# A change to a kernel

A Trainium2 kernel in raw Bass. Each change is traced through the code before it is run; then its result is given, and at the end why.

## The inputs

The reference program's inputs, by name, type and shape:

~~~text
x: float32 [8, 256, 128]
ctx_1024: float32 [8, 256, 128]
L0_xattn_Wq: float32 [128, 128]
L0_xattn_bq: float32 [128]
L0_xattn_Wk: float32 [128, 128]
L0_xattn_bk: float32 [128]
L0_xattn_Wv: float32 [128, 128]
L0_xattn_bv: float32 [128]
L0_xattn_Wo: float32 [128, 128]
L0_xattn_bo: float32 [128]
L0_ffn_gate_w: float32 [15, 128]
L0_ffn_fc1_w: float32 [15, 256, 128]
L0_ffn_fc1_b: float32 [15, 256]
L0_ffn_geglu_mult: float32 [15, 128]
L0_ffn_fc2_w: float32 [15, 128, 128]
L0_ffn_fc2_b: float32 [15, 128]
L0_ffn_s_fc1_w: float32 [512, 128]
L0_ffn_s_fc1_b: float32 [512]
L0_ffn_s_geglu_mult: float32 [256]
L0_ffn_s_fc2_w: float32 [128, 256]
L0_ffn_s_fc2_b: float32 [128]
~~~

## The kernel

This version passes the check below. Parts that the changes do not touch are left out, as marked.

~~~python
from contextlib import ExitStack
import numpy as np
import concourse.bass as bass
from concourse import mybir
F32 = mybir.dt.float32
BF16 = mybir.dt.bfloat16
I32 = mybir.dt.int32
U32 = mybir.dt.uint32
ACT = mybir.ActivationFunctionType
ALU = mybir.AluOpType
AX = mybir.AxisListType
P = 128
BATCHES, SEQ, D = 8, 256, 128
HEADS = 16
HD = D // HEADS
QT = SEQ // P
TILES = BATCHES * QT
E, TOPK, F, FS = 15, 3, 128, 256
SHARED = FS // F
EA = E + SHARED
SCALE = float(HD) ** -0.5
# ... lines 22 to 27 left out
T = BATCHES * SEQ
ROW = D + 2
REGION = T + P
UNIT = REGION // P
UNROLL = 4
SLOT_TILES = -(-(T * TOPK // P + E - 1) // UNROLL) * UNROLL
# ... lines 34 to 40 stand in the diff
K_ROWS = [(0, 0, 1), (1, 0, 1), (2, 0, 1), (3, 1, 1), (4, 1, 1), (5, 2, 1)]
QX_ROWS = [(0, 0, 2), (2, 0, 1)]
KX_ROWS = [(0, 0, 1), (1, 0, 1), (2, 1, 1)]
M_ROW = 6 * HD
S_SLOTS = [(0, 2), (2, 4), (4, 6), (6, 8), (8, 10), (10, 11), (11, 12)] + [(12, 12)] * 5
class Batch:
    def __init__(self, c, turn=None):
        self.c, self.turn = c, turn
    def __add__(self, n):
        return Batch(self.c + n, self.turn)
    @property
    def real(self):
        return 0 <= self.c < BATCHES
    @property
    def par(self):
        return self.c % 2
    def val(self, per, k):
        v = per * self.c + k
        return v if self.turn is None else self.turn * (2 * per) + v
    def half(self, per, k):
        v = per * (self.c // 2) + k
        return v if self.turn is None else self.turn * per + v
    def tile(self, width):
        v = self.c * width
        return v if self.turn is None else self.turn * (2 * width) + v
def steps(eng, step):
    for c in range(-3, 1):
        step(Batch(c))
    with eng.Fori(0, 2) as turn:
        step(Batch(1, turn))
# ... lines 71 to 76 stand in the diff
    with ExitStack() as ctx:
        def sb(name, shape, dt=F32):
            return ctx.enter_context(nc.sbuf_tensor(name, shape, dt))
        def ps(name):
            return ctx.enter_context(nc.psum_tensor(name, [P, BANK], F32))
        def sem(name):
# ... lines 83 to 85 left out
        o_bank = [ps("o_bank0"), ps("o_bank1")]
        m_bank = [ps("m_bank0"), ps("m_bank1")]
        parts_dram = nc.dram_tensor("parts_dram", [2, 2, 3, P, SEQ], BF16).ap()
        slots_dram = nc.dram_tensor("slots_dram", [(E + 1) * REGION, ROW], F32).ap()
        y_dram = nc.dram_tensor("y_dram", [TOPK * T, D], F32).ap()
        ident = sb("ident", [P, P])
# ... lines 92 to 106 left out
        w1 = sb("w1", [D, EA, 2 * F])
        b1 = sb("b1", [F, EA, 2])
        w2 = sb("w2", [F, EA, D])
        mult = sb("mult", [F, EA])
        b1_row = sb("b1_row", [P, E + 1, 2 * F])
        b2_row = sb("b2_row", [P, E + 1, D])
        before = sb("before", [P, P], BF16)
# ... lines 114 to 117 left out
        full = sb("full", [P, SEQ // HEADS])
        tile_no = sb("tile_no", [P, SLOT_TILES])
        own = sb("own", [P, 1])
        pad_rows = sb("pad_rows", [P, ROW])
# ... lines 122 to 216 left out
        def within(m, first, n, w):
            flat = m[:].rearrange("p h t -> p (h t)").bitcast(F32)
            return flat[:, first:first + n * w].rearrange("p (n w) -> p n w", w=w)
        lmax = sb("lmax", [P, TILES])
# ... lines 221 to 232 left out
        to_slot = sb("to_slot", [P, TILES, TOPK], I32)
        picked = sb("picked", [P, TILES, TOPK, E])
        weight = sb("weight", [P, TILES, TOPK])
# ... lines 236 to 239 left out
        ends = sb("ends", [E, 1])
        passed = sb("passed", [E, 2, SLOT_TILES], BF16)
        tile_e = sb("tile_e", [P, SLOT_TILES], I32)
        tile_row = sb("tile_row", [P, SLOT_TILES])
        tile_row_i = sb("tile_row_i", [P, SLOT_TILES], I32)
        slot_row = sb("slot_row", [P, SLOT_TILES])
        pad_at = sb("pad_at", [P, 16], I32)
        gelu = within(qy[0], 0, 4, SEQ)
        act_ = within(qy[0], 4 * SEQ, 4, SEQ)
        slots = within(qy[1], 0, UNROLL, ROW)
        hb = within(qy[1], UNROLL * ROW, UNROLL, 2 * F)
        sxT = within(ky[0], 0, UNROLL, P)
        ge = within(ky[0], UNROLL * P, UNROLL, F)
        ae = within(ky[0], 2 * UNROLL * P, UNROLL, F)
# ... lines 254 to 261 stand in the diff
        less_max = sem("less_max")
        exp_gate = sem("exp_gate")
        w2_scaled = sem("w2_scaled")
        iotas = sem("iotas")
        mask_ready = sem("mask_ready")
        ranked = sem("ranked")
# ... lines 268 to 281 left out
        slot_in = [sem(f"slot_in{u}") for u in range(UNROLL)]
        x_turned = sem("x_turned")
        sxT_evac = sem("sxT_evac")
        h_done = sem("h_done")
        hb_ready = sem("hb_ready")
        ge_done = sem("ge_done")
        a_done = sem("a_done")
        aT_done = sem("aT_done")
        aT_evac = sem("aT_evac")
        y_done = sem("y_done")
        home_step = sem("home_step")
        y_ready = sem("y_ready")
        y_taken = sem("y_taken")
        scattered = [sem(f"scattered{u}") for u in range(UNROLL)]
# ... lines 296 to 298 left out
        h_bank = s_bank + t_bank
        y_all = [m[:].rearrange("p h t -> p (h t)").bitcast(F32).rearrange("p (t d) -> p t d", d=D)
                 for m in (qx[0], kx[0], qx[1])]
        def reg_values(src, engine, top, why):
            return nc.values_load_multi_w_load_instructions(src, engines=[engine], min_val=0, max_val=top,
                                                            skip_runtime_bounds_check_because=why)[1]
        def rows(dram, par, which, first, n):
            return dram[par, which, first:first + n].rearrange("r (d h) t -> (r d) (h t)", h=HEADS)
        block = ctx.enter_context(nc.Block())
        @block.sync
        def _(sp):
# ... lines 310 to 325 left out
            def load(dst, which, table, par, done):
                for row, first, n in table:
                    sp.dma_start(dst[row * HD:(row + n) * HD].rearrange("p h t -> p (h t)"),
                                 rows(parts_dram, par, which, first, n)).then_inc(done, 16)
            def step(b):
                if (b + 1).real:
                    c, par = b + 1, (b + 1).par
                    if (b + -1).real:
                        sp.wait_ge(t_done, (b + -1).val(GROUPS, GROUPS))
                    else:
                        sp.wait_ge(y_zeroed, 4)
                    sp.wait_ge(parts_out[par], c.half(48, 48))
                    load(qy[par], 0, Q_ROWS, par, y_load[par])
                    load(ky[par], 1, K_ROWS, par, y_load[par])
                if (b + 3).real:
                    if (b + 1).real:
                        sp.wait_ge(v_done, (b + 1).val(1, 1))
                    sp.dma_start(ctxT[(b + 3).par][:], ins["ctxT"][:, bass.ds((b + 3).tile(SEQ), SEQ)]
                                 ).then_inc(ctx_in[(b + 3).par], 16)
                if (b + 2).real:
                    c, par = b + 2, (b + 2).par
                    sp.wait_ge(hi_ready, c.val(1, 1))
                    store_part(par, 0)
                    sp.wait_ge(mid_ready, c.val(1, 1))
                    store_part(par, 1)
                    sp.wait_ge(parts_out[par], c.half(48, 32))
                    if not b.real:
                        sp.wait_ge(x_zeroed, 4)
                    load(qx[par], 0, QX_ROWS, par, x_load[par])
                    load(kx[par], 1, KX_ROWS, par, x_load[par])
                    sp.wait_ge(lo_ready, c.val(1, 1))
                    store_part(par, 2)
                if b.c == -1:
                    sp.dma_start(w1[:], ins["w1T"]).then_inc(ffn_w_in, 16)
                    sp.dma_start(w2[:], ins["w2T"]).then_inc(ffn_w_in, 16)
                    sp.dma_start(b1[:], ins["b1"]).then_inc(ffn_w_in, 16)
                    sp.dma_start(mult[:], ins["mult"]).then_inc(ffn_w_in, 16)
                    sp.dma_start(b1_row[:].rearrange("p e f -> p (e f)"),
                                 ins["b1_row"].partition_broadcast(P)).then_inc(ffn_w_in, 16)
                    sp.dma_start(b2_row[:].rearrange("p e f -> p (e f)"),
                                 ins["b2_row"].partition_broadcast(P)).then_inc(ffn_w_in, 16)
            steps(sp, step)
            sp.wait_ge(iotas, IOTAS)
            sp.dma_start(slots_dram[E * REGION:E * REGION + P, :], pad_rows[:]).then_inc(padded, 16)
            sp.wait_ge(tables_ready, TABLES)
            at = reg_values(pad_at[0:1, 0:E], mybir.EngineType.SP, E * REGION, "a region has room for its rows")
            for e in range(E):
# ... lines 373 to 387 stand in the diff
                for k in range(TOPK):
                    sp.dma_start(y_all[k][:, c * n:(c + 1) * n, :], y_v[k, :, c * n:(c + 1) * n, :]).then_inc(y_in[c], 16)
            out_v = out.rearrange("b (j p) d -> p (b j) d", p=P)
            for c in range(CHUNKS):
                sp.wait_ge(combined, (c + 1) * n * TOPK)
                sp.dma_start(out_v[:, c * n:(c + 1) * n, :], x1_all[:, c * n:(c + 1) * n, :]).then_inc(out_done, 16)
            sp.wait_ge(out_done, 16 * CHUNKS)
        @block.tensor
        def _(pe):
            mm = nc.tensor.matmul
            def s_group(b, g):
# ... lines 399 to 409 left out
                mm(view[:, :, keys - P:], identb[:], mask_s[:, None, :].to_broadcast([P, len(heads), P]),
                   start=True, stop=True)
                for k, h in enumerate(heads):
                    last = mm(view[:, k, :], qx[b.par][:, h, tile * P:(tile + 1) * P], kx[b.par][:, h, 0:keys],
                              start=False, stop=True, skip_group_check=True)
                last.then_inc(s_done, 1)
            def t_group(b, g):
# ... lines 417 to 431 left out
                mm(view[:, :, 0:P], identb[:], mask_t[:, None, :].to_broadcast([P, len(heads), P]),
# ... lines 433 to 460 left out
            def qk_proj(b):
# ... lines 462 to 466 left out
                mm(m_bank[1][:, SEQ:2 * SEQ], wk[:], ctxT[b.par][:], start=True, stop=True).then_inc(qk_done, 1)
# ... lines 468 to 527 left out
            def step(b):
                for slot in range(GROUPS):
                    if (b + 1).real:
                        for g in range(*S_SLOTS[slot]):
                            s_group(b + 1, g)
                    if b.real:
                        t_group(b, slot)
                    if slot == 0 and (b + 2).real:
                        xn_transposes(b + 2)
                    if slot == 2 and (b + 2).real:
                        qk_proj(b + 2)
                    if slot == 3 and (b + -1).real:
                        o_transposes(b + -1)
                    if slot == 4 and (b + 1).real:
                        v_proj(b + 1)
                    if slot == 6 and (b + -1).real:
                        on_transposes(b + -1)
                    if slot == 8 and (b + -1).real:
                        out_proj(b + -1)
                    if slot == 9 and (b + 1).real:
                        m_transposes(b + 1)
                    if slot == 10 and (b + -1).real:
                        x1n_transposes(b + -1)
                    if slot == 11 and (b + -1).real:
                        gate_logits(b + -1)
                    if slot == 1 and (b + -1).real:
                        av_burst(b + -1, BURSTS - 1)
                    if slot % 2 and slot >= 3 and b.real:
                        av_burst(b, (slot - 3) // 2)
            steps(pe, step)
            def rank(r):
                t0, t1 = ROUNDS[r]
                view = m_bank[0][:, 0:(t1 - t0) * E].rearrange("p (t e) -> p t e", e=E)
                pe.wait_ge(mask_ready, r + 1)
                last = mm(view, before[:], mask_e[:, t0:t1, :], start=True, stop=True)
                for t in range(t1 - 1):
                    lo = max(t + 1, t0)
                    last = mm(view[:, lo - t0:, :], ones[:], mask_e[:, t:t + 1, :].to_broadcast([P, t1 - lo, E]),
# ... lines 566 to 569 left out
            for t in range(TILES):
                mm(m_bank[1][0:E, 0:16], mask_e[:, t, :], ones[:, 0:16], start=(t == 0), stop=(t == TILES - 1))
            for t in range(TILES):
                last = mm(m_bank[1][:, 16:16 + E], ones[:], mask_e[:, t, :], start=False, stop=True,
# ... lines 574 to 576 left out
            mm(o_bank[0][0:E, 0:16], upto[0:E, 0:E], n_tiles_b[:].to_broadcast([E, 16]), start=True, stop=True
               ).then_inc(ends_done, 1)
            pe.wait_ge(passed_ready, 1)
            mm(o_bank[1][:, 0:2 * SLOT_TILES], ones[0:E, :], passed[:].rearrange("p a j -> p (a j)"),
# ... lines 581 to 584 left out
            with pe.Fori(0, BATCHES // 2) as i:
                for k in range(2):
                    xc = x1nT_all[:, bass.ds((2 * i + k) * SEQ, SEQ)]
                    for h in range(SHARED):
                        n = 2 * k + h
                        pe.wait_ge(sh_a, 4 * i + 1)
                        mm(h_bank[n][:, 0:SEQ], w1[:, E + h, 0:F], xc, start=True, stop=True)
                        mm(h_bank[n][:, SEQ:], w1[:, E + h, F:], xc, start=True, stop=True).then_inc(sh_h_done, 1)
                for k in range(2):
                    pe.wait_ge(sh_a, 4 * i + 2 * k + 3)
                    pe.wait_ge(sh_added, 2 * i + k + 1)
                    for t in range(QT):
                        yb = o_bank[k][:, t * P:(t + 1) * P]
                        mm(yb, ones32[:], b2_row[0:1, E, :], start=True, stop=False)
                        for h in range(SHARED):
                            last = mm(yb, act_[:, 2 * k + h, t * P:(t + 1) * P], w2[:, E + h, :],
# ... lines 601 to 634 stand in the diff
            def step(b):
                for slot in range(GROUPS):
                    if b.real:
                        g = slot
                        act.wait_ge(t_done, b.val(GROUPS, g + 1))
                        if g >= 4:
                            act.wait_ge(av_done, b.val(BURSTS, (g - 4) // 2 + 1))
                        elif (b + -1).real:
# ... lines 643 to 645 left out
                    if slot == 0 and (b + 2).real:
# ... lines 647 to 649 left out
                        nc.scalar.activation(xnT[:], m_bank[0][:, 0:SEQ], ACT.Identity).then_inc(xnT_evac, 1)
                    if slot == 2 and (b + 2).real:
# ... lines 652 to 654 left out
                        for k, bias in enumerate((bq, bk)):
                            nc.scalar.activation(qk32[:, k, :], m_bank[1][:, k * SEQ:(k + 1) * SEQ], ACT.Identity,
                                                 bias=bias[:]).then_inc(qk_evac, 1)
                    if slot == 2 and (b + -1).real:
                        act.wait_ge(av_done, (b + -1).val(BURSTS, BURSTS))
                        nc.scalar.activation(o_sb[:], o_bank[(b + -1).par][:], ACT.Identity).then_inc(o_evac, 1)
                    if slot == 6 and (b + -1).real:
                        act.wait_ge(onT_done, (b + -1).val(1, 1))
                        nc.scalar.activation(onT[:], m_bank[0][:, 0:SEQ], ACT.Identity).then_inc(onT_evac, 1)
                    if slot == 9 and (b + 1).real:
# ... lines 665 to 667 left out
                        nc.scalar.activation(mT[:], m_bank[0][:].bitcast(BF16)[0:3 * HEADS, 0:SEQ],
                                             ACT.Identity).then_inc(mT_evac, 1)
# ... lines 670 to 676 left out
                    if slot == 10 and (b + -1).real:
                        act.wait_ge(x1nT_done, (b + -1).val(1, 1))
                        for dst in (x1nT[:], x1nT_all[:, bass.ds((b + -1).tile(SEQ), SEQ)]):
                            nc.scalar.activation(dst, m_bank[1][:, 0:SEQ], ACT.Identity).then_inc(x1nT_evac, 1)
                        nc.scalar.activation(rows_all[:, bass.ds((b + -1).tile(QT), QT), 0:D], x1n[:],
                                             ACT.Identity).then_inc(x1n_saved, 1)
            steps(act, step)
            for r, (t0, t1) in enumerate(ROUNDS):
                act.wait_ge(less_max, r + 1)
                nc.scalar.activation(probs_e[:, t0:t1, 0:E], probs_e[:, t0:t1, 0:E], ACT.Exp).then_inc(exp_gate, 1)
            act.wait_ge(ffn_w_in, 16 * 6)
            with act.Fori(0, BATCHES // 2) as i:
                for n in range(4):
                    act.wait_ge(sh_h_done, 4 * i + n + 1)
# ... lines 691 to 716 stand in the diff
            for i in range(2):
                flat = ky[i][:].rearrange("p h t -> p (h t)").bitcast(F32)
                nc.vector.memset(flat, 0.0).then_inc(ky_zero, 1)
                dve.wait_ge(ky_zero, i + 1)
                nc.vector.memset(flat[32:64], ones_pair).then_inc(y_zeroed, 1)
            nc.vector.memset(probs_e[:], -1.0).then_inc(ky_zero, 1)
# ... lines 723 to 742 left out
            def tiles_of(arr, b):
                return [arr[:, bass.ds(b.tile(QT) + t, 1), :].rearrange("p o d -> p (o d)") for t in range(QT)]
            def step(b):
                for slot in range(GROUPS):
# ... lines 747 to 755 left out
                    if slot == 4 and (b + -1).real:
                        c = b + -1
                        dve.wait_ge(oT_done, c.val(1, 1))
                        view = m_bank[0][:].rearrange("p (g w) -> p g w", w=32)
                        nc.vector.reciprocal(rden[:], view[:, :, 2 * HD:4 * HD:HD]).then_inc(recip_done, 1)
                        dve.wait_ge(recip_done, c.val(1, 1))
                        nc.vector.tensor_tensor(
                            on[:].rearrange("p t (g i d) -> p (t g) i d", i=2, d=HD),
                            view[:, :, 0:2 * HD].rearrange("p g (i d) -> p g i d", d=HD),
                            rden[:, :, :, None].to_broadcast([P, QT * 8, 2, HD]), ALU.mult).then_inc(norm_done, 1)
                    if slot == 5 and (b + 1).real:
# ... lines 767 to 772 left out
                        for i in range(2):
                            nc.vector.tensor_tensor(
# ... lines 775 to 777 left out
                                ALU.add).then_inc(v_evac, 1)
# ... lines 779 to 782 left out
                    if slot == 7 and (b + 3).real:
                        c = b + 3
                        first = (x_in, 16) if c.c == 0 else (x_rest_in, 16)
                        layer_norm_stats(tiles_of(x_all, c), stats1, mv1, ln1_stats, ln1_mv, c, first)
                    if slot == 8 and (b + 3).real:
# ... lines 788 to 791 left out
                        for t, src in enumerate(tiles_of(x_all, c)):
                            nc.vector.tensor_scalar(xn[:, t, :], src, mv1[:, t, 0:1], rstd1[:, t:t + 1],
                                                    ALU.subtract, ALU.mult).then_inc(xn_ready, 1)
                    if slot == 9 and (b + -1).real:
# ... lines 796 to 798 left out
                        nc.vector.tensor_tensor(
                            x1_all[:, bass.ds(c.tile(QT), QT), :], m_bank[1][:, 0:QT * D].rearrange("p (t d) -> p t d", d=D),
                            x_all[:, bass.ds(c.tile(QT), QT), :], ALU.add).then_inc(x1_ready, 1)
                        layer_norm_stats(tiles_of(x1_all, c), stats2, mv2, ln2_stats, ln2_mv, c,
                                         (x1_ready, c.val(1, 1)))
                    if slot == 10 and (b + -1).real:
# ... lines 805 to 808 left out
                        for t, src in enumerate(tiles_of(x1_all, c)):
                            nc.vector.tensor_scalar(x1n[:, t, :], src, mv2[:, t, 0:1], rstd2[:, t:t + 1],
                                                    ALU.subtract, ALU.mult).then_inc(x1n_ready, 1)
# ... lines 812 to 823 left out
            def choose(r):
# ... lines 825 to 832 left out
                nc.vector.tensor_tensor(pe_, lg, wide(lmax), ALU.subtract).then_inc(less_max, 1)
# ... lines 834 to 849 left out
                chained(nc.vector.tensor_reduce(wsum[:, ts], pe_, AX.X, ALU.add))
                chained(nc.vector.tensor_scalar(wsum[:, ts], wsum[:, ts], 1e-20, None, ALU.add))
                chained(nc.vector.reciprocal(winv[:, ts], wsum[:, ts]))
                nc.vector.tensor_tensor(comb[:, ts, :], pe_, wide(winv), ALU.mult)
                dve.wait_ge(ranked, r + 1)
                dve.wait_ge(iotas, IOTAS)
                chained(nc.vector.tensor_tensor(
                    place[:, ts, :], m_bank[0][:, 0:n * E].rearrange("p (t e) -> p t e", e=E),
                    place0[:, None, :].to_broadcast([P, n, E]), ALU.add))
                chained(nc.vector.tensor_tensor(place[:, ts, :], place[:, ts, :], marked[:, ts, 0:E], ALU.mult))
# ... lines 860 to 862 left out
                nc.vector.tensor_scalar(rows_all[:, ts, D + 1:], top_place[:, ts, 1:2], -1.0, None, ALU.add)
                nc.vector.tensor_scalar(to_slot[:, ts, :], top_place[:, ts, 0:TOPK], -1.0, None, ALU.add
                                        ).then_inc(offs_ready, 1)
                chained(nc.vector.tensor_tensor(
                    picked[:, ts], place[:, ts, None, :].to_broadcast([P, n, TOPK, E]),
                    top_place[:, ts, 0:TOPK, None].to_broadcast([P, n, TOPK, E]), ALU.is_equal))
                chained(nc.vector.tensor_tensor(
                    picked[:, ts], picked[:, ts], comb[:, ts, None, :].to_broadcast([P, n, TOPK, E]), ALU.mult))
                nc.vector.tensor_reduce(weight[:, ts, :], picked[:, ts], AX.X, ALU.add)
# ... lines 872 to 874 left out
            chained(nc.vector.tensor_tensor(tile_ge[:], m_bank[1][0:E, 0:16], full[0:E, :], ALU.is_gt))
            chained(nc.vector.tensor_reduce(n_tiles[:], tile_ge[:], AX.X, ALU.add))
            nc.vector.tensor_copy(n_tiles_b[:], n_tiles[:]).then_inc(n_ready, 1)
            nc.vector.tensor_scalar(skip[:], n_tiles[:], -1.0, float(UNIT), ALU.mult, ALU.add)
            nc.vector.scalar_tensor_tensor(out=pad_at[:, 0:E], in0=m_bank[1][:, 16:16 + E], scalar=-1.0, in1=place0[:],
                                           op0=ALU.add, op1=ALU.add).then_inc(tables_ready, 1)
            dve.wait_ge(ends_done, 1)
            chained(nc.vector.tensor_copy(ends[:], o_bank[0][0:E, 0:1]))
            nc.vector.tensor_scalar(passed[:, 0, :], tile_no[0:E, :], ends[:], None, ALU.is_ge)
            nc.vector.tensor_scalar(passed[:, 1, :], tile_no[0:E, :], ends[:], skip[:], ALU.is_ge, ALU.mult
                                    ).then_inc(passed_ready, 1)
            dve.wait_ge(tiles_known, 1)
            nc.vector.tensor_copy(tile_e[:], o_bank[1][:, 0:SLOT_TILES])
            chained(nc.vector.tensor_tensor(tile_row[:], o_bank[1][:, SLOT_TILES:2 * SLOT_TILES], tile_no[:], ALU.add))
            chained(nc.vector.tensor_scalar(tile_row[:], tile_row[:], float(E * UNIT), float(P), ALU.min, ALU.mult))
            nc.vector.tensor_copy(tile_row_i[:], tile_row[:]).then_inc(tables_ready, 1)
            nc.vector.tensor_scalar(slot_row[:], tile_row[:], own[:], None, ALU.add).then_inc(tables_ready, 1)
            dve.wait_ge(ffn_w_in, 16 * 6)
            for e in range(EA):
# ... lines 894 to 902 stand in the diff
                    nc.vector.scalar_tensor_tensor(out=act_[:, n, :], in0=h_bank[n][:, 0:SEQ], scalar=b1[:, E + n % 2, 0:1],
                                                   in1=gelu[:, n, :], op0=ALU.add, op1=ALU.mult).then_inc(sh_a, 1)
                for k in range(2):
                    dve.wait_ge(sh_y_done, 2 * i + k + 1)
# ... lines 907 to 949 stand in the diff
                for k in range(TOPK):
                    for t in range(c * n, (c + 1) * n):
                        if k:
                            dve.wait_ge(combined, c * n * TOPK + (k - 1) * n + t - c * n + 1)
                        nc.vector.scalar_tensor_tensor(out=x1_all[:, t, :], in0=y_all[k][:, t, :],
                                                       scalar=weight[:, t, k:k + 1], in1=x1_all[:, t, :],
                                                       op0=ALU.mult, op1=ALU.add).then_inc(combined, 1)
        @block.gpsimd
        def _(pool):
            g = nc.gpsimd
            for k, m in enumerate((ident, identb)):
                g.memset(m[:], 0.0).then_inc(const_zero, 1)
                pool.wait_ge(const_zero, k + 1)
                g.affine_select(out=m[:], in_=m[:], compare_op=ALU.not_equal, fill=1.0, base=0,
                                pattern=[[-1, P]], channel_multiplier=1).then_inc(consts, 1)
            for k, (m, step_, mult_) in enumerate(((mask_s, -1, 1), (mask_t, 1, -1))):
                g.memset(m[:], 0.0).then_inc(const_zero, 1)
                pool.wait_ge(const_zero, k + 3)
                g.affine_select(out=m[:], in_=m[:], compare_op=ALU.is_ge, fill=MASKED, base=0,
                                pattern=[[step_, P]], channel_multiplier=mult_).then_inc(consts, 1)
# ... lines 970 to 977 left out
            g.memset(ones[:], 1.0).then_inc(iotas, 1)
            g.memset(ones32[:], 1.0).then_inc(iotas, 1)
            for k, (m, first) in enumerate(((before, -1), (upto, 0))):
                g.memset(m[:], 1.0).then_inc(const_zero, 1)
                pool.wait_ge(const_zero, k + 5)
                g.affine_select(out=m[:], in_=m[:], compare_op=ALU.is_ge, fill=0.0, base=first,
                                pattern=[[1, P]], channel_multiplier=-1).then_inc(iotas, 1)
# ... lines 985 to 991 stand in the diff
            pool.wait_ge(const_zero, 8)
            g.memset(pad_rows[:, D:D + 1], NOBODY).then_inc(iotas, 1)
            def rstd(b, mv, ve, out_, s_mv, s_ve, s_out):
                pool.wait_ge(s_mv, b.val(QT, QT))
                g.tensor_tensor(ve[:], mv[:, :, 1], eps[:], ALU.add).then_inc(s_ve, 1)
# ... lines 997 to 1000 left out
            def step(b):
                if b.c == -3:
                    for i in range(2):
                        g.memset(qy[i][:].rearrange("p h t -> p (h t)").bitcast(F32), 0.0).then_inc(y_zeroed, 1)
                        g.memset(vaug[i][:], 0.0).then_inc(v_ones, 1)
                    pool.wait_ge(v_ones, 2)
                    for i in range(2):
                        for k in range(2):
                            v = vaug[i][:].rearrange("p t (g i) w -> p (t g) (i w)", i=2)
                            g.memset(v[:, :, k * 40 + 2 * HD:k * 40 + 2 * HD + 1], 1.0).then_inc(v_ones, 1)
                if (b + 2).real:
                    c = b + 2
                    par = c.par
                    pool.wait_ge(hi_ready, c.val(1, 1))
                    g.tensor_tensor(rest[:], qk32[:], parts[par][:, 0], ALU.subtract).then_inc(rest_ready, 1)
                    pool.wait_ge(mid_ready, c.val(1, 1))
                    g.tensor_tensor(parts[par][:, 2], rest[:], parts[par][:, 1], ALU.subtract).then_inc(lo_ready, 1)
                if (b + 3).real:
                    c = b + 3
                    rstd(c, mv1, ve1, rstd1, ln1_mv, ln1_ve, ln1_rstd)
                if (b + 1).real:
                    c = b + 1
                    pool.wait_ge(s_reduced, c.val(GROUPS, GROUPS))
                    if b.real:
                        pool.wait_ge(mT_done, b.val(1, 1))
                    g.tensor_tensor(cut(0), negm[:], zero32[:], ALU.add).then_inc(mcut, 1)
                    pool.wait_ge(mcut, c.val(3, 1))
                    g.tensor_tensor(mrest[:], negm[:], cut(0), ALU.subtract).then_inc(mcut, 1)
                    pool.wait_ge(mcut, c.val(3, 2))
                    g.tensor_tensor(cut(1), mrest[:], zero32[:], ALU.add).then_inc(mcut, 1)
                    pool.wait_ge(mcut, c.val(3, 3))
                    g.tensor_tensor(cut(2), mrest[:], cut(1), ALU.subtract).then_inc(msplit, 1)
                if (b + 1).real:
                    c = b + 1
                    xs = x_all[:, bass.ds(c.tile(QT), QT), :]
                    pool.wait_ge(xn_ready, c.val(QT, QT))
                    g.tensor_tensor(xs, xs, bo[:], ALU.add).then_inc(xb_ready, 1)
                if (b + -1).real:
                    rstd(b + -1, mv2, ve2, rstd2, ln2_mv, ln2_ve, ln2_rstd)
            pool.wait_ge(attn_w_in, 16 * 11)
            steps(pool, step)
            pool.wait_ge(iotas, IOTAS)
            for r, (t0, t1) in enumerate(ROUNDS):
                pool.wait_ge(offs_ready, r + 1)
                pool.wait_ge(x1n_saved, t1 // QT)
                for t in range(t0, t1):
                    for k in range(TOPK):
# ... lines 1048 to 1061 stand in the diff
_HOST = {
    "x": lambda a: a["x"],
    "ctxT": lambda a: a["ctx_1024"].reshape(BATCHES * SEQ, D).T,
    "WqT": lambda a: by_dim(a["L0_xattn_Wq"]).T,
    "WkT": lambda a: by_dim(a["L0_xattn_Wk"]).T,
    "WvT": lambda a: a["L0_xattn_Wv"].T,
    "WoT": lambda a: a["L0_xattn_Wo"].T,
# ... lines 1069 to 1072 left out
    "gateT": lambda a: a["L0_ffn_gate_w"].T,
    "w1T": lambda a: _stack(a["L0_ffn_fc1_w"].reshape(E, 2, F, D), a["L0_ffn_s_fc1_w"].reshape(2, SHARED, F, D)
                            .transpose(1, 0, 2, 3)).transpose(3, 0, 1, 2).reshape(D, EA, 2 * F),
    "b1": lambda a: _stack(a["L0_ffn_fc1_b"].reshape(E, 2, F), a["L0_ffn_s_fc1_b"].reshape(2, SHARED, F)
                           .transpose(1, 0, 2)).transpose(2, 0, 1),
    "w2T": lambda a: _stack(a["L0_ffn_fc2_w"], a["L0_ffn_s_fc2_w"].reshape(D, SHARED, F).transpose(1, 0, 2))
    .transpose(2, 0, 1),
    "mult": lambda a: _stack(a["L0_ffn_geglu_mult"], a["L0_ffn_s_geglu_mult"].reshape(SHARED, F)).T,
    "b1_row": lambda a: _stack(a["L0_ffn_fc1_b"].reshape(1, -1).T, a["L0_ffn_s_fc1_b"].reshape(-1, 1)[0:2 * F]).T,
    "b2_row": lambda a: _stack(a["L0_ffn_fc2_b"], a["L0_ffn_s_fc2_b"].reshape(1, D)).reshape(1, (E + 1) * D),
# ... lines 1083 to 1085 left out
def _stack(a, b):
    return np.concatenate([a, b], axis=0)
# ... lines 1088 to 1100 left out
~~~

## The check

Each version is built for the chip and then run in the instruction-level simulator with its race detector on. The run must end, and the outputs must be finite and agree with the reference within bounds. A version can fail by a data race, a semaphore race, a deadlock, NaN or inf, wrong values, a read of memory that it has not written, or a refusal by the build. The simulator fills memory that was never written with NaN and refuses most reads of bytes that still belong to an earlier tile.

## Change 1, to the kernel above

~~~diff
--- before.py
+++ after.py
@@ -34,7 +34,7 @@
 BODIES = SLOT_TILES // UNROLL
 CHUNKS = 4
 ROUNDS = [(0, 16)]
-IOTAS = 10
+IOTAS = 9
 TABLES = 3
 NOBODY = 1.0e6
 Q_ROWS = [(0, 0, 3), (3, 0, 2), (5, 0, 1)]
@@ -71,6 +71,24 @@
         step(Batch(2, turn))
     for c in range(5, BATCHES + 1):
         step(Batch(c))
+class Group:
+    def __init__(self, c, turn=None):
+        self.c, self.turn = c, turn
+    def __add__(self, n):
+        return Group(self.c + n, self.turn)
+    @property
+    def real(self):
+        return 0 <= self.c < BODIES
+    def val(self, per, k):
+        v = per * self.c + k
+        return v if self.turn is None else self.turn * per + v
+def group_steps(eng, step, first, full):
+    for c in range(first, full):
+        step(Group(c))
+    with eng.Fori(0, BODIES - 1 - full) as turn:
+        step(Group(full, turn))
+    for c in range(BODIES - 1, BODIES + 1):
+        step(Group(c))
 def head_of(r, i, j):
     return 8 * r + 2 * j + i
 def build(nc, ins, out):
@@ -254,8 +272,7 @@
         aeT = within(ky[0], 3 * UNROLL * P, UNROLL, P)
         ye = within(ky[1], 0, UNROLL, D)
         which_k = sb("which_k", [P, UNROLL])
-        home_f = sb("home_f", [P, UNROLL])
-        nowhere = sb("nowhere", [P, 1], I32)
+        home_f = sb("home_f", [P, SLOT_TILES])
         home = sb("home", [P, UNROLL], I32)
         held = sb("held", [P, SLOT_TILES])
         seq = sem("gate_math")
@@ -373,15 +390,19 @@
                 sp.dma_start(slots_dram[bass.ds(at[e], P), :], pad_rows[:]).then_inc(padded, 16)
             sp.wait_ge(padded, 16 * (E + 1))
             sp.wait_ge(dispatched, 16 * TILES * TOPK)
-            with sp.Fori(0, BODIES) as i:
-                row = reg_values(tile_row_i[0:1, bass.ds(UNROLL * i, UNROLL)], mybir.EngineType.SP, E * REGION,
+            def load_group(g):
+                row = reg_values(tile_row_i[0:1, bass.ds(g.val(UNROLL, 0), UNROLL)], mybir.EngineType.SP, E * REGION,
                                  "the last region's first row is the maximum")
                 for u in range(UNROLL):
-                    sp.wait_ge(x_turned, UNROLL * i + u + 1)
-                    sp.wait_ge(home_step, 3 * i + 3)
+                    if (g + -1).real:
+                        sp.wait_ge(x_turned, (g + -1).val(UNROLL, u + 1))
+                        sp.wait_ge(home_step, (g + -1).val(3, 3))
                     sp.dma_start(slots[:, u, :], slots_dram[bass.ds(row[u], P), :]).then_inc(slot_in[u], 16)
+            load_group(Group(0))
+            with sp.Fori(0, BODIES - 1) as turn:
+                load_group(Group(1, turn))
             for u in range(UNROLL):
-                sp.wait_ge(scattered[u], 16 * (BODIES + 1))
+                sp.wait_ge(scattered[u], 16 * BODIES)
             y_v = y_dram.rearrange("(k t p) d -> k p t d", k=TOPK, p=P)
             n = TILES // CHUNKS
             for c in range(CHUNKS):
@@ -601,34 +622,52 @@
                                       start=False, stop=(h == SHARED - 1))
                     last.then_inc(sh_y_done, 1)
             pe.wait_ge(sh_added, 2 + BATCHES)
-            with pe.Fori(0, BODIES) as i:
-                ex = reg_values(tile_e[0:1, bass.ds(UNROLL * i, UNROLL)], mybir.EngineType.PE, E, "counts at most E ends")
+            def experts_at(g, eng):
+                return reg_values(tile_e[0:1, bass.ds(g.val(UNROLL, 0), UNROLL)], eng, E, "counts at most E ends")
+            def step(g):
+                now, prev, nxt = g, g + -1, g + 1
+                ex = experts_at(now, mybir.EngineType.PE) if now.real else None
+                ex_prev = experts_at(prev, mybir.EngineType.PE) if prev.real else None
                 def turn_x(u):
-                    pe.wait_ge(slot_in[u], 16 * i + 16)
-                    nc.tensor.transpose(m_bank[u // 2][:, (u % 2) * P:(u % 2 + 1) * P], slots[:, u, 0:D], ident[:]).then_inc(x_turned, 1)
+                    if nxt.real:
+                        pe.wait_ge(slot_in[u], nxt.val(16, 16))
+                        nc.tensor.transpose(m_bank[0][:, u * P:(u + 1) * P], slots[:, u, 0:D], ident[:]
+                                            ).then_inc(x_turned, 1)
                 def fc1(u):
-                    pe.wait_ge(sxT_evac, 2 * i + u // 2 + 1)
-                    mm(h_bank[u][:, 0:2 * F], sxT[:, u, :],
-                       w1[:, bass.ds(ex[u], 1), :].rearrange("p o f -> p (o f)"), start=True, stop=True).then_inc(h_done, 1)
+                    if now.real:
+                        pe.wait_ge(sxT_evac, now.val(2, u // 2 + 1))
+                        if prev.real:
+                            pe.wait_ge(hb_ready, prev.val(UNROLL, u + 1))
+                        mm(h_bank[u][:, 0:2 * F], sxT[:, u, :], w1[:, bass.ds(ex[u], 1), :].rearrange("p o f -> p (o f)"),
+                           start=True, stop=True).then_inc(h_done, 1)
                 def turn_a(u):
-                    pe.wait_ge(a_done, UNROLL * i + u + 1)
-                    nc.tensor.transpose(m_bank[u % 2][:, 0:P], ae[:, u, :], ident[:]).then_inc(aT_done, 1)
+                    if prev.real:
+                        pe.wait_ge(a_done, prev.val(UNROLL, u + 1))
+                        nc.tensor.transpose(m_bank[1][:, (u % 2) * P:(u % 2 + 1) * P], ae[:, u, :], ident[:]
+                                            ).then_inc(aT_done, 1)
                 def fc2(u):
-                    pe.wait_ge(aT_evac, UNROLL * i + u + 1)
-                    pe.wait_ge(y_taken, UNROLL * i + u + 1)
-                    mm(o_bank[u % 2][:, 0:D], aeT[:, u, :],
-                       w2[:, bass.ds(ex[u], 1), :].rearrange("p o f -> p (o f)"), start=True, stop=True).then_inc(y_done, 1)
+                    if prev.real:
+                        pe.wait_ge(aT_evac, prev.val(2, u // 2 + 1))
+                        if (prev + -1).real and u % 2 == 0:
+                            pe.wait_ge(y_taken, (prev + -1).val(UNROLL, u + 2))
+                        mm(o_bank[u // 2][:, (u % 2) * D:(u % 2 + 1) * D], aeT[:, u, :],
+                           w2[:, bass.ds(ex_prev[u], 1), :].rearrange("p o f -> p (o f)"), start=True, stop=True
+                           ).then_inc(y_done, 1)
+                fc1(0)
+                turn_a(0)
+                turn_a(1)
+                fc1(1)
                 for u in range(UNROLL):
                     turn_x(u)
-                fc1(0)
-                fc1(1)
                 fc1(2)
-                turn_a(0)
+                fc2(0)
+                fc2(1)
+                turn_a(2)
+                turn_a(3)
                 fc1(3)
-                fc2(0)
-                for u in range(1, UNROLL):
-                    turn_a(u)
-                    fc2(u)
+                fc2(2)
+                fc2(3)
+            group_steps(pe, step, -1, 2)
         @block.scalar
         def _(act):
             act.wait_ge(attn_w_in, 16 * 11)
@@ -691,26 +730,37 @@
                     act.wait_ge(sh_a, 4 * i + 1)
                     nc.scalar.activation(gelu[:, n, :], h_bank[n][:, SEQ:], ACT.Gelu,
                                          bias=b1[:, E + n % 2, 1:2]).then_inc(sh_gelu, 1)
-            with act.Fori(0, BODIES) as i:
+            def step(g):
+                now, prev, nxt = g, g + -1, g + 1
                 def evac_x(k):
-                    act.wait_ge(x_turned, UNROLL * i + 2 * k + 2 + UNROLL)
-                    nc.scalar.activation(sxT[:, 2 * k:2 * k + 2, :], m_bank[k][:, 0:2 * P].rearrange("p (u q) -> p u q", u=2),
-                                         ACT.Identity).then_inc(sxT_evac, 1)
+                    if nxt.real:
+                        act.wait_ge(x_turned, nxt.val(UNROLL, UNROLL))
+                        if now.real:
+                            act.wait_ge(h_done, now.val(UNROLL, 2 * k + 2))
+                        nc.scalar.activation(sxT[:, 2 * k:2 * k + 2, :],
+                                             m_bank[0][:, 2 * k * P:(2 * k + 2) * P].rearrange("p (u q) -> p u q", u=2),
+                                             ACT.Identity).then_inc(sxT_evac, 1)
                 def gelu_e(u):
-                    act.wait_ge(hb_ready, UNROLL * i + u + 1)
-                    nc.scalar.activation(ge[:, u, :], hb[:, u, F:], ACT.Gelu).then_inc(ge_done, 1)
-                def evac_a(u):
-                    act.wait_ge(aT_done, UNROLL * i + u + 1)
-                    nc.scalar.activation(aeT[:, u, :], m_bank[u % 2][:, 0:P], ACT.Identity).then_inc(aT_evac, 1)
+                    if now.real:
+                        act.wait_ge(hb_ready, now.val(UNROLL, u + 1))
+                        nc.scalar.activation(ge[:, u, :], hb[:, u, F:], ACT.Gelu).then_inc(ge_done, 1)
+                def evac_a(k):
+                    if prev.real:
+                        act.wait_ge(aT_done, prev.val(UNROLL, 2 * k + 2))
+                        if (prev + -1).real:
+                            act.wait_ge(y_done, (prev + -1).val(UNROLL, 2 * k + 2))
+                        nc.scalar.activation(aeT[:, 2 * k:2 * k + 2, :],
+                                             m_bank[1][:, 0:2 * P].rearrange("p (u q) -> p u q", u=2),
+                                             ACT.Identity).then_inc(aT_evac, 1)
+                gelu_e(0)
+                evac_a(0)
+                gelu_e(1)
                 evac_x(0)
+                gelu_e(2)
+                evac_a(1)
+                gelu_e(3)
                 evac_x(1)
-                gelu_e(0)
-                gelu_e(1)
-                gelu_e(2)
-                evac_a(0)
-                gelu_e(3)
-                for u in range(1, UNROLL):
-                    evac_a(u)
+            group_steps(act, step, -1, 2)
         @block.vector
         def _(dve):
             ones_pair = float(np.uint32(0x3F803F80).view(np.float32))
@@ -894,9 +944,6 @@
                 nc.vector.tensor_scalar(w2[:, e, :], w2[:, e, :], mult[:, e:e + 1], None, ALU.mult).then_inc(w2_scaled, 1)
             nc.vector.memset(lmax[:, 0:1], 0.0).then_inc(sh_a, 1)
             nc.vector.memset(lmax[:, 1:2], 0.0).then_inc(sh_added, 2)
-            nc.vector.memset(lmax[:, 2:3], 0.0).then_inc(x_turned, UNROLL)
-            nc.vector.memset(lmax[:, 3:4], 0.0).then_inc(home_step, 3)
-            nc.vector.memset(lmax[:, 8:9], 0.0).then_inc(y_taken, 2)
             with dve.Fori(0, BATCHES // 2) as i:
                 for n in range(4):
                     dve.wait_ge(sh_gelu, 4 * i + n + 1)
@@ -907,43 +954,70 @@
                     tile = x1_all[:, bass.ds((2 * i + k) * QT, QT), :]
                     nc.vector.tensor_tensor(tile, o_bank[k][:, 0:QT * D].rearrange("p (t d) -> p t d", d=D), tile,
                                             ALU.add).then_inc(sh_added, 1)
-            with dve.Fori(0, BODIES) as i:
-                ex = reg_values(tile_e[0:1, bass.ds(UNROLL * i, UNROLL)], mybir.EngineType.DVE, E, "counts at most E ends")
+            def step(g):
+                now, prev, nxt = g, g + -1, g + 1
+                def experts_at(at):
+                    return reg_values(tile_e[0:1, bass.ds(at.val(UNROLL, 0), UNROLL)], mybir.EngineType.DVE, E,
+                                      "counts at most E ends")
+                ex = experts_at(now) if now.real else None
+                ex_prev = experts_at(prev) if prev.real else None
                 def bias1(u):
-                    dve.wait_ge(h_done, UNROLL * i + u + 1)
-                    nc.vector.tensor_tensor(hb[:, u, :], h_bank[u][:, 0:2 * F],
-                                            b1_row[:, bass.ds(ex[u], 1), :].rearrange("p o f -> p (o f)"),
-                                            ALU.add).then_inc(hb_ready, 1)
+                    if now.real:
+                        dve.wait_ge(h_done, now.val(UNROLL, u + 1))
+                        if prev.real and u == 0:
+                            dve.wait_ge(a_done, prev.val(UNROLL, UNROLL))
+                        nc.vector.tensor_tensor(hb[:, u, :], h_bank[u][:, 0:2 * F],
+                                                b1_row[:, bass.ds(ex[u], 1), :].rearrange("p o f -> p (o f)"),
+                                                ALU.add).then_inc(hb_ready, 1)
                 def geglu(u):
-                    dve.wait_ge(ge_done, UNROLL * i + u + 1)
-                    nc.vector.tensor_tensor(ae[:, u, :], hb[:, u, 0:F], ge[:, u, :], ALU.mult).then_inc(a_done, 1)
+                    if now.real:
+                        dve.wait_ge(ge_done, now.val(UNROLL, u + 1))
+                        if prev.real:
+                            dve.wait_ge(aT_done, prev.val(UNROLL, u + 1))
+                        nc.vector.tensor_tensor(ae[:, u, :], hb[:, u, 0:F], ge[:, u, :], ALU.mult).then_inc(a_done, 1)
                 def bias2(u):
-                    dve.wait_ge(y_done, UNROLL * i + u + 1)
-                    dve.wait_ge(scattered[u], 16 * i + 16)
-                    nc.vector.tensor_tensor(ye[:, u, :], o_bank[u % 2][:, 0:D],
-                                            b2_row[:, bass.ds(ex[u], 1), :].rearrange("p o f -> p (o f)"),
-                                            ALU.add).then_inc(y_taken, 1)
-                    if u == 0:
-                        dve.wait_ge(home_step, 3 * i + 6)
-                    nc.vector.tensor_copy(home[:, u:u + 1], home_f[:, u:u + 1]).then_inc(y_ready, 1)
+                    if prev.real:
+                        dve.wait_ge(y_done, prev.val(UNROLL, u // 2 * 2 + 2))
+                        if (prev + -1).real:
+                            dve.wait_ge(scattered[u], prev.val(16, 0))
+                        nc.vector.tensor_tensor(ye[:, u, :], o_bank[u // 2][:, (u % 2) * D:(u % 2 + 1) * D],
+                                                b2_row[:, bass.ds(ex_prev[u], 1), :].rearrange("p o f -> p (o f)"),
+                                                ALU.add).then_inc(y_taken, 1)
+                        nc.vector.tensor_copy(home[:, u:u + 1], home_f[:, bass.ds(prev.val(UNROLL, u), 1)]
+                                              ).then_inc(y_ready, 1)
+                def home_op(k):
+                    if not nxt.real:
+                        return
+                    at = bass.ds(nxt.val(UNROLL, 0), UNROLL)
+                    if k == 0:
+                        dve.wait_ge(x_turned, nxt.val(UNROLL, UNROLL))
+                        if now.real:
+                            dve.wait_ge(home_step, now.val(3, 3))
+                        op = nc.vector.tensor_tensor(which_k[:], slots[:, :, D + 1], slot_row[:, at], ALU.subtract)
+                    elif k == 1:
+                        dve.wait_ge(home_step, nxt.val(3, 1))
+                        op = nc.vector.tensor_scalar(which_k[:], which_k[:], 1.0, -1.0, ALU.min, ALU.max)
+                    else:
+                        dve.wait_ge(home_step, nxt.val(3, 2))
+                        op = nc.vector.scalar_tensor_tensor(out=home_f[:, at], in0=which_k[:], scalar=float(T),
+                                                            in1=slots[:, :, D], op0=ALU.mult, op1=ALU.add)
+                    op.then_inc(home_step, 1)
                 bias1(0)
                 bias1(1)
-                nc.vector.tensor_tensor(which_k[:], slots[:, :, D + 1], slot_row[:, bass.ds(UNROLL * i, UNROLL)],
-                                        ALU.subtract).then_inc(home_step, 1)
                 geglu(0)
-                dve.wait_ge(home_step, 3 * i + 4)
-                nc.vector.tensor_scalar(which_k[:], which_k[:], 1.0, -1.0, ALU.min, ALU.max).then_inc(home_step, 1)
                 bias1(2)
-                dve.wait_ge(home_step, 3 * i + 5)
-                nc.vector.scalar_tensor_tensor(out=home_f[:], in0=which_k[:], scalar=float(T), in1=slots[:, :, D],
-                                               op0=ALU.mult, op1=ALU.add).then_inc(home_step, 1)
                 geglu(1)
+                home_op(0)
+                bias2(0)
+                home_op(1)
+                bias2(1)
+                home_op(2)
+                geglu(2)
                 bias1(3)
-                geglu(2)
-                bias2(0)
+                bias2(2)
+                bias2(3)
                 geglu(3)
-                for u in range(1, UNROLL):
-                    bias2(u)
+            group_steps(dve, step, -1, 2)
             n = TILES // CHUNKS
             for c in range(CHUNKS):
                 dve.wait_ge(y_in[c], 16 * TOPK)
@@ -985,7 +1059,6 @@
             g.iota(place0[:], pattern=[[REGION, E]], base=1, channel_multiplier=0, **kw).then_inc(iotas, 1)
             g.iota(full[:], pattern=[[P, SEQ // HEADS]], base=0, channel_multiplier=0, **kw).then_inc(iotas, 1)
             g.iota(tile_no[:], pattern=[[1, SLOT_TILES]], base=0, channel_multiplier=0, **kw).then_inc(iotas, 1)
-            g.iota(nowhere[:], pattern=[[1, 1]], base=TOPK * T, channel_multiplier=0).then_inc(iotas, 1)
             g.iota(own[:], pattern=[[1, 1]], base=0, channel_multiplier=1, **kw).then_inc(iotas, 1)
             g.iota(rows_all[:, :, D], pattern=[[P, TILES]], base=T, channel_multiplier=1, **kw).then_inc(const_zero, 1)
             g.memset(pad_rows[:], 0.0).then_inc(const_zero, 1)
@@ -1048,14 +1121,11 @@
                         g.indirect_dma_start(out=slots_dram, out_offset=bass.IndirectOffsetOnAxis(
                             ap=to_slot[:, t, k:k + 1].bitcast(U32), axis=0), in_=rows_all[:, t, :],
                             in_offset=None).then_inc(dispatched, 16)
-            for u in range(UNROLL):
-                g.indirect_dma_start(out=y_dram, out_offset=bass.IndirectOffsetOnAxis(
-                    ap=nowhere[:].bitcast(U32), axis=0), in_=pad_rows[:, 0:D], in_offset=None,
-                    bounds_check=TOPK * T - 1, oob_is_err=False).then_inc(scattered[u], 16)
             with pool.Fori(0, BODIES) as i:
                 for u in range(UNROLL):
-                    pool.wait_ge(y_ready, UNROLL * i + u + 1)
-                    g.tensor_tensor(held[:, bass.ds(UNROLL * i + u, 1)], own[:], own[:], ALU.add)
+                    if u % 2 == 0:
+                        pool.wait_ge(y_ready, UNROLL * i + u + 2)
+                        g.tensor_tensor(held[:, bass.ds(UNROLL * i + u, 1)], own[:], own[:], ALU.add)
                     g.indirect_dma_start(out=y_dram, out_offset=bass.IndirectOffsetOnAxis(
                         ap=home[:, u:u + 1].bitcast(U32), axis=0), in_=ye[:, u, :], in_offset=None,
                         bounds_check=TOPK * T - 1, oob_is_err=False).then_inc(scattered[u], 16)
~~~

### Trace

1. The diff, hunk by hunk.
- Constants: `IOTAS` 10 to 9.
- New class `Group` and `group_steps`, with prologue, loop and epilogue.
- Buffers: `home_f` becomes [P, SLOT_TILES]; `nowhere` goes.
- SP: `load_group`, `slots`, `slot_in`, `x_turned`, `home_step`; final `scattered` target 16*BODIES.
- PE: `turn_x` now all in `m_bank[0]`, `turn_a` in `m_bank[1]` halves, `fc2` in `o_bank[u // 2]` halves, new order.
- ACT: `evac_x(k)` reads halves of `m_bank[0]`; `evac_a(k)` takes pairs.
- DVE: three seeding memsets removed; steps reordered; `home_op`.
- Pool: the `nowhere` iota and the seeding scatters are removed; one `y_ready` wait per pair.

2. Constants. T = 2048, so SLOT_TILES = 48 + 14 = 62, rounded up to 64, and BODIES = 16. `group_steps(…, -1, 2)` runs c = -1, 0, 1, then `Fori(0, 13)` for c = 2..14, then 15 and 16. In the loop the prev-prev group is c = 0 and the next is c = 3, both real; at turn 12 the next group is 15. SP runs group 0 and then 1..15. One iota increment is removed and `IOTAS` falls by one. `home_f` grows by 240 bytes per partition.

3. Removed seeds. `x_turned` lost 4, `home_step` 3, `y_taken` 2, and each `scattered[u]` 16. The new waits count from zero: for group 1, `x_turned` u+1 and `home_step` 3. `scattered[u]` ends at 16*16, as SP waits. Is the first load into `slots` (aliasing `qy[1]`) still after the attention reads? SP waits `tables_ready` 3, whose DVE increments follow `dve.wait_ge(tiles_known, 1)`, a PE result issued after all t_groups. That closes it.

4. `slots` reuse. The load of group g waits for the transpose of the same u in g-1 and for `home_step` 3(g-1)+3, which is the last DVE read of `slots`. Closed.

5. `m_bank[1]`. `turn_a(0)`, `turn_a(1)` write both halves, and `evac_a(0)` waits `aT_done` 4*prev+2. `turn_a(2)` follows `fc2(0)`, which waits `aT_evac` 2*prev+1, so the read is over. The next step's `turn_a(0)` follows `fc2(2)`, which waited 2*prev+2. Ordered both ways.

6. `o_bank`. `fc2(0)` waits `y_taken` of the group before, at 2, and `fc2(2)` at 4. `bias2(u)` waits `y_done` at the pair's end. No PE write meets a DVE read of the same bank.

7. `m_bank[0]`. The writer is `nc.tensor.transpose(m_bank[0][:, u * P:(u + 1) * P], …)`, for the next group. The readers are `evac_x(0)`, columns 0..255, and `evac_x(1)`, columns 256..511. Does PE wait for both reads of group g before it transposes group g+1?
PE order in step g is `fc1(0)`, `turn_a(0)`, `turn_a(1)`, `fc1(1)`, `turn_x(0..3)`, `fc1(2)`. `fc1(u)` waits `sxT_evac` at `now.val(2, u // 2 + 1)`: 2g+1 for u = 0 and 1, and 2g+2 only for u = 2, which comes after `turn_x`.
First trip: step -1 transposes group 0 (`x_turned` = 4), and ACT issues `evac_x(0)` (`sxT_evac` 1) then `evac_x(1)` (`sxT_evac` 2). In step 0 PE waits `sxT_evac` 1 twice and `turn_a` is skipped. It then waits `slot_in[u]` 32 and writes `m_bank[0]`.

8. Does `slot_in[u]` 32 carry an order from ACT? The load of group 1 waits `x_turned` u+1 (PE) and `home_step` 3 (DVE). The DVE `home_op` calls of step -1 wait for `x_turned` 4 and their own increments. No ACT increment is in that chain, so `evac_x(1)` of group 0 is not covered.

9. Middle trip, g = 5. PE before `turn_x` has `sxT_evac` 11, `hb_ready` 18, `a_done` 18 and `slot_in` 112. `evac_x(1)` of group 5 makes `sxT_evac` 12 and is ACT's last instruction of step 4, after `gelu_e(3)`. `a_done` 18 needs `ge_done` 18, that is `gelu_e(1)` of step 4, which is earlier. `home_step` 18 comes from DVE step 4 before `bias1(3)`, while `gelu_e(3)` needs `bias1(3)`. PE's earlier `fc2(2)` needs only `evac_a(1)` of step 4, also before `evac_x(1)`. Nothing PE waits on includes `evac_x(1)`. Last trip: step 14 transposes group 15 with the same gap.
The pair is therefore unordered: `turn_x(2)` and `turn_x(3)` overwrite the columns that `evac_x(1)` reads, and `turn_x(0)` shares its bank. The Trainium skill's PSUM page says that a TensorE write and a ScalarE read in one bank and quadrant at once is a collision, and that such accesses need a semaphore by bank. The DMA latency probably keeps them apart in time, but that is not an order.

10. `sxT`, `hb`, `ge`, `ae`, `aeT`. `evac_x(k)` waits `h_done` 2k+2 of now; `bias1(0)` waits `a_done` of prev at 4, which also frees `ge`; `geglu` waits `aT_done` of prev; `evac_a` waits `y_done`. `h_bank[u]` is protected by `hb_ready` of prev. All close.

11. `home_f` for group 15 is written in DVE step 14 and read in step 16, and no `home_step` 48 is awaited on DVE. `bias1(0)` of step 15 waits `a_done` 60, raised by `geglu(3)`, which is issued after `home_op(2)`; the PSUM page gives VectorE a strict FIFO queue. This is far weaker than step 7. `ye[:, u, :]` and `home` wait `scattered[u]` 16*prev. Pool waits `y_ready` 4i+2 and 4i+4, each covering its pair.

12. Deadlock. PE step g `turn_x` needs DVE step g-1 `home_op(2)`, which needs x_turned of step g-1. `fc2(0)` needs ACT `evac_a(0)`, after `gelu_e(0)`, after `bias1(0)`, after `fc1(0)`, already issued. `evac_x(1)` needs `fc1(3)`, which needs only earlier groups' work. No cycle.

13. Weighing. The counts, loop ends and removed seeds hold. The one firm fault is the missing order between `evac_x(1)` of group g and `turn_x` of group g+1 in `m_bank[0]`, present from step 0 on every trip. The `sxT_evac` wait that would cover it belongs to `fc1(2)`, after the transposes. The race detector should report this pair first. The forecast is a data race in PSUM.

Verdict before the run: it fails with a data race (chance of passing: 7 in 100).

### Result

The version failed with a data race.

~~~text
PsumBankConflict: PSUM bank conflict (core 0): PE WRITE(m_bank0) and the earlier Activation READ(m_bank0) both use PSUM bank 6, partitions 0-31, and nothing orders them: the earlier instruction is Activation instruction #195 and engine PE is only synchronized with Activation instructions through #194.
Prior Instruction I-2815 : ACT Activation wait:S[x_turned]>=4 out=[dt.float32@ky0_set+256:[[2048, 128], [1, 256]]] in=[dt.float32@m_bank0_set+256:[[512, 128], [1, 256]], 0, 1, 0] func=ActivationFunctionType.Identity  update:S[sxT_evac]++1
Current Instruction I-1892 :  PE Matmult wait:S[slot_in0]>=32 out=[dt.float32@m_bank0_set:[[512, 128], [1, 128]]] in=[dt.float32@ident_set:[[128, 128], [1, 128]], dt.float32@qy1_set:[[2048, 128], [1, 128]]] start_tensor_calc=True stop_tensor_calc=True is_transpose=True tile_size=(128, 128) tile_position=(0, 0)  update:S[x_turned]++1
~~~

## Trying a fix

Step 7 found it. The read, Activation #195, is `evac_x(1)` of group 0 (`@m_bank0_set+256`); the write, waiting `slot_in0` at 32, is `turn_x(0)` of group 1. PE knows ACT through #194. `turn_x` must wait for `sxT_evac` 2g+2.

~~~diff
--- before.py
+++ after.py
@@ -631,4 +631,6 @@
                 def turn_x(u):
                     if nxt.real:
+                        if now.real and u == 0:
+                            pe.wait_ge(sxT_evac, now.val(2, 2))
                         pe.wait_ge(slot_in[u], nxt.val(16, 16))
                         nc.tensor.transpose(m_bank[0][:, u * P:(u + 1) * P], slots[:, u, 0:D], ident[:]
~~~

With `sxT_evac` at 2g+2 both reads of group g precede all four transposes of g+1. The risk is deadlock: `evac_x(1)` of group g stands in ACT step g-1 and needs `gelu_e(3)` and `fc1(3)` of that step, all fed by PE work already issued. Step -1 skips the wait. The other banks and buffers close on recount; a later fault that this one hid is the remaining doubt. Chance of passing: 88 in 100.

The patched version passed the check.

The run confirms the cause and the one added wait; the patched version was not run on a chip. The patch cures the fault: both reads must end before PE rewrites `m_bank[0]`. It gives up PE running `turn_x` while `evac_x(1)` still reads, which one shared bank cannot allow. The packing and the new step order stay. The printed lines show no second place to mend.

## Why change 1 failed

The Trainium skill's PSUM page orders engines by bank and quadrant, so disjoint columns do not help. Before the change, `fc1(2)` and its wait for the second evacuation stood between one body's transposes and the next body's.

On a chip, an overlap would give `PSUM_COLLISION` and mostly wrong reads by the skill page. Whether the load's latency always keeps the accesses apart was not run, so actual harm is unclear.

The trace in hindsight. The trace's verdict was right. Step 7 decided it by placing `turn_x` before `fc1(2)`, and step 8 closed the detour through `slot_in`; the message confirms both for group 0.

Step 12 is false: `fc1(3)` "needs only earlier groups' work". It waits `sxT_evac` 2g+2, group g's own evacuation, and stands on PE behind `turn_x`, `fc2(0)`, `fc2(1)` and `turn_a(3)` of that step. The conclusion of no cycle stands: the patched version, with the same order, passed.

Step 3 says too much of `tables_ready`: the increment on the `pad_at` instruction stands before `dve.wait_ge(tiles_known, 1)`, and only the other two follow it. A wait for all three still covers them, so its conclusion holds. It also leans on the left-out increment of `tiles_known`. Step 7's "only for `u = 2`" leaves out `fc1(3)`, which waits for the same count and also comes after `turn_x`, so nothing changes. Step 9's "DMA latency probably keeps them apart" is a guess the result does not test. Step 11's weaker doubt, `home_step` 48 never awaited on DVE, also stands in the patched version, which settles it for the checker only.

To carry over. When a change moves or packs work in a PSUM bank, check that each engine's access is ordered after every earlier access that another engine makes to the same bank and 32-partition quadrant, whatever columns the two touch, and not just after the part that an earlier wait happened to cover.
